# A change to a kernel

A Trainium2 kernel in Tile. Each change is traced through the code before it is run; then its result is given, and at the end why.

## The inputs

From the reference program:

~~~python
kernel_name = 'mk_gnn_preln_d1_gnn_r8_49c34e'
_drawn_inputs = setup_inputs
def setup_inputs(seed: int=0):
    np.random.seed(seed)
    _w = jnp.asarray
    def _rec_inputs():
        import jax
        import jax.numpy as jnp
        _gk = jax.random.key(seed)
        x = -0.000202 + 1 * jax.random.normal(jax.random.fold_in(_gk, 1), (12500, 128), jnp.float32)
        _s = jax.random.randint(jax.random.fold_in(_gk, 2), (200000,), 0, 12500, jnp.int32)
        _d = jax.random.randint(jax.random.fold_in(_gk, 3), (200000,), 0, 12500, jnp.int32)
        _loop = jnp.arange(12500, dtype=jnp.int32)
        src = jnp.concatenate([_s, _d, _loop])
        dst = jnp.concatenate([_d, _s, _loop])
        _o = jnp.argsort(dst, stable=True)
        src = src[_o]
        dst = dst[_o]
        edge_attr_64 = 0.000155561 + 1.00019 * jax.random.normal(jax.random.fold_in(_gk, 11), (412500, 64), jnp.float32)
        return (x, src, dst, edge_attr_64)
    x, src, dst, edge_attr_64 = _rec_inputs()
    def _L0_gnn_setup():
        import jax, jax.numpy as jnp
        import numpy as np
        N_NODES, N_EDGES = (6250, 75000)
        NODE_DIM, EDGE_DIM = (128, 64)
        H, HD = (4, 32)
        key = jax.random.key(seed)
        k = jax.random.split(key, 6)
        node_features = jax.random.normal(k[0], (N_NODES, NODE_DIM), jnp.float32)
        edge_indices = jax.random.randint(k[1], (2, N_EDGES), 0, N_NODES, jnp.int32)
        edge_features = jax.random.normal(k[2], (N_EDGES, EDGE_DIM), jnp.float32)
        W_node = jax.random.normal(k[3], (H * HD, NODE_DIM), jnp.float32) / np.sqrt(NODE_DIM).astype(np.float32)
        W_edge = jax.random.normal(k[4], (H * HD, EDGE_DIM), jnp.float32) / np.sqrt(EDGE_DIM).astype(np.float32)
        a = jax.random.normal(k[5], (H, 3 * HD), jnp.float32)
        return {'node_features': node_features, 'edge_indices': edge_indices, 'edge_features': edge_features, 'W_node': W_node, 'W_edge': W_edge, 'a': a}
    _L0_gnn_all = _L0_gnn_setup()
    _L0_gnn_in = {k: v for k, v in _L0_gnn_all.items() if k in ('W_node', 'W_edge', 'a')}
    del _L0_gnn_all
    return {'x': x, 'src': src, 'dst': dst, 'edge_attr_64': edge_attr_64, 'L0_gnn_W_node': _L0_gnn_in['W_node'], 'L0_gnn_W_edge': _L0_gnn_in['W_edge'], 'L0_gnn_a': _L0_gnn_in['a']}
def setup_inputs(seed=0):
    import zlib
    import numpy as np
    out = dict(_drawn_inputs(seed))
    spreads = {}
    factors = {}
    for name, (base, spread) in spreads.items():
        noise = np.random.default_rng([zlib.crc32(name.encode()), seed]).standard_normal(out[name].shape)
        drawn = base * np.exp(spread * noise) if base else spread * noise
        out[name] = jnp.asarray(drawn.astype(out[name].dtype))
    for name, factor in factors.items():
        out[name] = (out[name] * factor).astype(out[name].dtype)
    return out
~~~

## The kernel

This version passes the check below. Parts that the changes do not touch are left out, as marked.

~~~python
from contextlib import ExitStack
import concourse.bass as bass
import concourse.tile as tile
from concourse import mybir
from concourse.bass import ds
from concourse.masks import make_identity
from concourse._compat import with_exitstack
F32 = mybir.dt.float32
BF16 = mybir.dt.bfloat16
I32 = mybir.dt.int32
U8 = mybir.dt.uint8
AF = mybir.ActivationFunctionType
OP = mybir.AluOpType
AX = mybir.AxisListType
ENG = mybir.EngineType
P = 128
N = 12500
D = 128
E = 412500
K = 64
H = 4
HD = D // H
T = 7
CE = T * P
CT = 2 * T
NCH = -(-E // CE)
LAST = -(-(E - (NCH - 1) * CE) // P)
SB = 4
CB = 2 * SB - 1
NBT = -(-NCH // CB)
ALONE = 4
NSC = -(-(NCH + CB) // 2)
NC2 = NSC * 2
HALF = 4 * P
MB = 2
MC = MB * CB
W = 32
RING = 4
AHEAD = 4
EARLY = 4
NB = -(-N // P)
NQ = NB * (P // W)
GB = 7
XB = 9
LOOSE = 1
XS = 3
RAW = (T * CB, XB)
R = 2 * SB * H
NQT = P // R
AW = HD + 3
HB = HD + 1
HS = AW + 1
ROW = H * HS
RUN = 256
BUF = max(CE, MC * 2 * AW)
BANKS = 2
BIG = 2.0**100
ROWSEMS = 8
NODE = H * 4
LEVELS = 5
RINGS = 8192
EPS = 1e-5
WQ = 50
COUNTED = 24
FIRST = 2
NEXT = 3
HALFROW = 2 * HS
SPAN = NEXT * ROW + HALFROW
def tiles_of(c):
    return 0 if c >= NCH else T if c < NCH - 1 else LAST
def chunk_of(b):
    return min(b * CB, NCH)
def merges():
    pairs = [(b, b + MB - 1) for b in range(0, NBT - ALONE, MB)]
    return pairs + [(b, b) for b in range(len(pairs) * MB, NBT)]
def merge_of(b):
    return next((i, j) for i, j in merges() if i <= b <= j)
def chunks_of(first, last):
    return chunk_of(last + 1) - chunk_of(first)
def base_of(b):
    return sum(4 * n for _, n, behind in parts() if behind < b)
def parts():
    got, b0 = [], 0
    for n in [GB] * (NB // GB - 1) + [GB - GB // 2, GB // 2]:
        last = (b0 + n) * P + 2 * W
        b = next((b for _, b in merges() if chunk_of(b + 1) * CE * N >= last * E), NBT - 1)
        got.append((b0, n, b if b0 + n < NB else NBT - 1))
        b0 += n
    return got
def groups_of(n):
    if n <= 4:
        return [(0, n, 0)]
    return [(0, 4, 0), (n - 4, 4, n - 4)]
# ... lines 94 to 106 left out
):
    nc = tc.nc
    NG = -(-NC2 // P)
    const = ctx.enter_context(tc.tile_pool(name="const", bufs=1))
    dram = ctx.enter_context(tc.tile_pool(name="dram", bufs=1, space=bass.MemoryType.DRAM))
    padded = dram.tile([NB * P + 1, ROW], F32, name="table")
    table = padded[:NB * P, :]
    near = dram.tile([NB * P, H], F32, name="near")
    near_b = near.bitcast(U8).rearrange("n c -> (n c)")
    pens = dram.tile([NC2, CE + 1], F32, name="pens")
    ident = const.tile([P, P], F32, name="ident")
    make_identity(nc, ident)
    rsame = const.tile([P, W], F32, name="rsame")
    tsel = const.tile([P, P // W], F32, name="tsel")
    riota = const.tile([P, W], F32, name="riota")
    nc.gpsimd.iota(riota, pattern=[[1, W]], base=0, channel_multiplier=0,
                   allow_small_or_imprecise_dtypes=True)
    eps = const.tile([P, 1], F32, name="eps")
    nc.gpsimd.memset(eps, EPS)
    rcol = const.tile([P, 1], F32, name="rcol")
    pid_c = const.tile([P, 1], I32, name="pid_c")
    nc.gpsimd.iota(pid_c, pattern=[[0, 1]], base=0, channel_multiplier=1)
    floor = const.tile([P, NC2], F32, name="floor")
    acc = const.tile([P, WQ, AW], F32, name="acc")
    wall = const.tile([P, ROW], F32, name="wall")
    fresh = const.tile([P, 1], I32, name="fresh")
    lastm = const.tile([P, NC2, 2], U8, name="lastm")
    new = const.tile([P, NC2], F32, name="new")
    shared = const.tile([P, NC2], I32, name="shared")
    q0 = shared[0:1, :]
    q_rel = shared[W:W + 1, :]
    least_b = const.tile([1, NBT, CB + 1], I32, name="least_b")
    wa3 = const.tile([P, 2 * SB, R], F32, name="wa3")
    ext = const.tile([P, NG, 3], F32, name="ext")
    bad = const.tile([1, NC2], F32, name="bad")
    left_row = bad[:, :NSC]
    logits = const.tile([P, T, R], F32, name="logits")
    pen_sb = const.tile([R, 2, CE + 1], F32, name="pen_sb")
    total = const.tile([1, 1], I32, name="total")
    marks = const.tile([1, 3, NC2], F32, name="marks")
    lowest, highest, bases = (marks[:, k, :] for k in range(3))
    lw = const.tile([P, CB, W * H], F32, name="lw")
    power = const.tile([P, LEVELS], I32, name="power")
    for k in range(LEVELS):
        nc.vector.memset(power[:, k:k + 1], W >> (k + 1))
    gate = const.tile([P, 1], F32, name="gate")
    carry_m = const.tile([P, 1], F32, name="carry_m")
    carry = const.tile([P, AW - 1], F32, name="carry")
    def open_constants():
        nc.vector.memset(carry, 0.0)
        nc.vector.memset(carry_m, 0.0)
        nc.vector.memset(pen_sb, 0.0)
        nc.vector.memset(logits, 0.0)
    def set_constants():
# ... lines 161 to 166 left out
        for b in range(NBT):
            if b == NBT - 1 or base_of(b + 1) > base_of(b):
                c = chunk_of(b + 1) - 1
                nc.vector.memset(highest[:, c:c + 1], float(base_of(b) + WQ - 2))
        for at in sorted({base_of(b) for b in range(NBT)}):
            of = [b for b in range(NBT) if base_of(b) == at]
            nc.vector.memset(bases[:, chunk_of(of[0]):chunk_of(of[-1] + 1)], float(at))
    near_sems = [tc.alloc_semaphore(f"near{k}") for k in range(2)]
    near_done = [0, 0]
    late_sems, late_done = [tc.alloc_semaphore("late")], [0]
    pen_sems = [tc.alloc_semaphore(f"pen{k}") for k in range(2)]
    pen_done = [0, 0]
    row_sems = [tc.alloc_semaphore(f"rows{k}") for k in range(ROWSEMS)]
    row_done = [0] * ROWSEMS
    indices = ctx.enter_context(tc.tile_pool(name="indices", bufs=AHEAD))
    opening = ctx.enter_context(tc.tile_pool(name="ring0", bufs=1))
    second = ctx.enter_context(tc.tile_pool(name="ring1", bufs=1))
    def index(b):
        t = indices.tile([P, CB, 2, T], I32, name="ends")
        nc.sync.dma_start(t.rearrange("p q w t -> p (q w t)"), ends[:, chunk_of(b) * 2 * T:(chunk_of(b) + CB) * 2 * T])
        return t
    with (
        tc.manual_schedule(),
        tc.tile_pool(name="prep3", bufs=2) as p3,
        tc.tile_pool(name="prep1", bufs=1) as p1,
        tc.tile_pool(name="prep2", bufs=2) as p2,
        tc.tile_pool(name="prep_ps1", bufs=1, space=bass.MemoryType.PSUM) as pp1,
        tc.tile_pool(name="prep_ps", bufs=2, space=bass.MemoryType.PSUM) as pps,
    ):
        early = [index(0)]
        raw = [pool.tile([P, T * CB, ROW], F32, name="hs") for pool in (opening, second)]
        def gather_raw(k):
            for i in range(RAW[k]):
                nc.gpsimd.indirect_dma_start(
                    out=raw[k][:, i, :D], out_offset=None, in_=x[:, :],
                    in_offset=bass.IndirectOffsetOnAxis(ap=early[k][:, i % CB, 0, i // CB:i // CB + 1], axis=0))
        gather_raw(0)
        wn = p1.tile([P, D], F32, name="wn")
        nc.scalar.dma_start(wn, w_node)
        we = p1.tile([P, 2, K], F32, name="we")
        for s in range(2):
            nc.scalar.dma_start(we[:, s, :], w_edge)
        ac = p1.tile([P, 3], F32, name="ac")
        nc.scalar.dma_start(ac, a_col)
        first = p1.tile([P, 1], F32, name="first")
        nc.scalar.activation(first, eps, AF.Sqrt)
        pid = p1.tile([P, 1], I32, name="pid")
        nc.vector.tensor_copy(pid, pid_c)
        pr = p1.tile([P, 2], I32, name="pr")
        nc.vector.tensor_scalar(pr[:, 0:1], pid, W - 1, None, op0=OP.bitwise_and)
        nc.vector.tensor_scalar(pr[:, 1:2], pid, 5, None, op0=OP.arith_shift_right)
        prf = p1.tile([P, 2], F32, name="prf")
# ... lines 219 to 226 left out
        tn = p1.tile([P, NB, H], F32, name="tn")
        loaded = []
        def load_extents():
            for g in range(NG):
                n = min(P, NC2 - g * P)
                dch = p3.tile([P, XB, D], F32, name="xg", bufs=5).rearrange("p b d -> p (b d)")[:, :CE].bitcast(I32)
                nc.sync.dma_start(dch[:n, :], dstc[g * P:g * P + n, :])
                loaded.append(dch)
        def lines():
            t = p3.tile([P, XB, D], F32, name="xg", bufs=5).rearrange("p b d -> p (b d)")
            return t[:, :NC2], t[:, NC2:2 * NC2]
        def extent(g):
            n = min(P, NC2 - g * P)
            dch = loaded[g]
            pen = p3.tile([P, XB, ROW], F32, name="rows", bufs=4).rearrange("p b d -> p (b d)")[:, :CE + 1]
            rise = p3.tile([P, XB, D], F32, name="xg", bufs=5).rearrange("p b d -> p (b d)")[:, :CE - 1].bitcast(I32)
            nc.vector.memset(pen[:, ::CE], -BIG)
            for a, b in ((0, CE // 2), (CE // 2, CE - 1)):
                held = pps.tile([P, CE // 2], F32, name="pt", bufs=3)
# ... lines 246 to 252 left out
        class Rows:
            pass
        sizes = [XS, 2 * XS] + [XB] * 8 + [2 * XS, 2 * XS, XS, NB - 8 * XB - 8 * XS]
        def load_rows(b0, n):
            s = Rows()
            s.b0, s.n, s.rows = b0, n, None
            at = b0 - NB
            if at >= 0:
                s.rows = raw[0][:, at:at + n, :] if at < RAW[0] else raw[1][:, at - RAW[0]:at - RAW[0] + n, :]
                s.x = s.rows[:, :, :D]
                return parted(s)
            full = min(n, (N - b0 * P) // P)
            s.x = p3.tile([P, XB, D], F32, name="xg", bufs=5)
# ... lines 266 to 272 left out
        def parted(s):
            n = s.n
            s.stats = p2.tile([P, XB, 2, 3], F32, name="stats", bufs=5)
            s.units = []
            for i0 in range(0, n, XS):
                u = Rows()
                u.s, u.i0, u.m = s, i0, min(XS, n - i0)
                u.hn = u.hT = None
                s.units.append(u)
            return s
        def measure(u):
            s = u.s
            for i in range(u.i0, u.i0 + u.m):
                nc.vector.bn_stats(s.stats[:, i, :, :].rearrange("p a b -> p (a b)"), s.x[:, i, :])
        def combine(s):
            n = s.n
            tot = p2.tile([P, XB, 2], F32, name="tot", bufs=5)
            nc.vector.tensor_tensor(tot[:, :n, :], s.stats[:, :n, 0, 1:], s.stats[:, :n, 1, 1:], op=OP.add)
            dif = p2.tile([P, XB], F32, name="dif", bufs=5)
            nc.vector.tensor_tensor(dif[:, :n], s.stats[:, :n, 0, 1], s.stats[:, :n, 1, 1], op=OP.subtract)
            nc.vector.scalar_tensor_tensor(dif[:, :n], dif[:, :n], D / 4.0, dif[:, :n], op0=OP.mult, op1=OP.mult)
            nc.vector.tensor_tensor(dif[:, :n], dif[:, :n], tot[:, :n, 1], op=OP.add)
            s.mean2, s.var = tot[:, :n, 0], dif[:, :n]
        def root(s):
            n = s.n
            s.rstd = p2.tile([P, XB], F32, name="rstd", bufs=5)
            nc.scalar.activation(s.rstd[:, :n], s.var, AF.Sqrt, bias=eps, scale=1.0 / D)
        def deviate(s):
            n = s.n
            nc.vector.reciprocal(s.rstd[:, :n], s.rstd[:, :n])
            s.shift = p2.tile([P, XB], F32, name="shift", bufs=5)
            nc.vector.scalar_tensor_tensor(s.shift[:, :n], s.mean2, -0.5, s.rstd[:, :n], op0=OP.mult, op1=OP.mult)
        def of_vector(u):
            return (u.s.b0 + u.i0) // XS % 3 == 0 and u.m == XS
        def normalize(u, own):
            s = u.s
            if u.hn is None:
                u.hn = p2.tile([P, XS, D], F32, name="hn", bufs=4)
            for i in own:
                k = slice(u.i0 + i, u.i0 + i + 1)
                if i or not of_vector(u):
                    nc.scalar.activation(u.hn[:, i, :], s.x[:, k, :].rearrange("p b d -> p (b d)"), AF.Identity,
                                         scale=s.rstd[:, k], bias=s.shift[:, k])
                else:
                    nc.vector.tensor_scalar(u.hn[:, i, :], s.x[:, k, :].rearrange("p b d -> p (b d)"),
                                            s.rstd[:, k], s.shift[:, k], op0=OP.mult, op1=OP.add)
        def turn(u):
            u.pt = pps.tile([P, XS, P], F32, name="pt", bufs=3)
            for i in range(u.m):
                nc.tensor.transpose(u.pt[:, i, :], u.hn[:, i, :], ident)
        def keep_turned(u):
            u.hT = p2.tile([P, XS, P], F32, name="hT", bufs=5)
            nc.vector.tensor_scalar(u.hT[:, :u.m, :], u.pt[:, :u.m, :], 0.0, None, op0=OP.max)
        def project(u):
            u.ph = pps.tile([P, XS, ROW], F32, name="ph")
            for i in range(u.m):
                nc.tensor.matmul(u.ph[:, i, :], u.hT[:, i, :], wall, start=True, stop=True)
        def keep_rows(u):
            s = u.s
            if s.rows is None:
                s.rows = p3.tile([P, XB, ROW], F32, name="rows", bufs=4)
            rows = s.rows[:, u.i0:u.i0 + u.m, :]
            nc.scalar.copy(rows, u.ph[:, :u.m, :])
        def set_ones(u):
            rows = u.s.rows[:, u.i0:u.i0 + u.m, :]
            nc.vector.memset(rows.rearrange("p b (h k) -> p b h k", h=H)[:, :, :, HD:HD + 2], 1.0)
        def write(s):
            nc.scalar.dma_start(table[s.b0 * P:(s.b0 + s.n) * P, :].rearrange("(b p) c -> p b c", p=P),
                                s.rows[:, :s.n, :])
        def keep_logits(s):
            nc.vector.tensor_copy(tn[:, s.b0:s.b0 + s.n, :],
                                  s.rows[:, :s.n, :].rearrange("p b (h k) -> p b h k", h=H)[:, :, :, AW])
        def keep_near():
            pn = pp1.tile([P, H * P], F32, name="pn")[:NB, :].rearrange("p (h i) -> p h i", h=H)
            for h in range(H):
                nc.tensor.transpose(pn[:, h, :], tn[:, :, h], ident)
            turned = p1.tile([NB, P, H], F32, name="turned")
            nc.scalar.copy(turned.rearrange("b p h -> b h p"), pn)
            nc.sync.dma_start(near.rearrange("(b p) h -> b (p h)", p=P), turned.rearrange("b p h -> b (p h)"))
# ... lines 352 to 355 left out
        def load_next():
            s = load_rows(starts[len(groups)], sizes[len(groups)])
            groups.append(s)
            units.extend(s.units)
            if len(groups) == 3:
                early.append(index(1))
                gather_raw(1)
            if len(groups) == tables:
                early.extend(index(b) for b in range(2, AHEAD))
        class Step:
            def __init__(self, engine, busy, lag, behind, rank, emit):
                self.engine, self.busy, self.lag, self.behind, self.rank, self.emit = engine, busy, lag, behind, rank, emit
        def lead_in():
# ... lines 369 to 426 left out
        a_diag = p1.tile([P, 3, H], F32, name="a_diag")
        pw = pp1.tile([P, D], F32, name="pw")
        pa = pp1.tile([P, 2 * H], F32, name="pb")
        wall_h = wall.rearrange("p (h k) -> p h k", h=H)
        def prepare_wall():
            nc.vector.tensor_tensor(a_diag, ac[:, :, None].to_broadcast([P, 3, H]),
                                    tsel[:, None, :].to_broadcast([P, 3, H]), op=OP.mult)
            nc.tensor.transpose(pw, wn, ident)
            nc.tensor.matmul(pa, wn, a_diag[:, 0:2, :].rearrange("p j h -> p (j h)"), start=True, stop=True)
        def set_wall():
            nc.vector.tensor_copy(wall_h[:, :, :HD], pw.rearrange("p (h d) -> p h d", h=H))
            nc.vector.tensor_copy(wall_h[:, :, AW - 1], pa[:, :H])
            nc.vector.tensor_copy(wall_h[:, :, AW], pa[:, H:])
        def edge_matrix():
            pe = pp1.tile([P, H], F32, name="pw")
            nc.tensor.matmul(pe, we.rearrange("p s k -> p (s k)"), a_diag[:, 2, :], start=True, stop=True)
            for s in range(2):
                for j in range(CB):
                    c = 2 * j + s
                    at = (j + (j >= SB)) * R + (c if c < CB else c + 1) % (CB + 1) * H
                    if j == CB // 2:
                        at = CB // 2 * R + (c % CB * H + R if s else (CB - 1) * H)
                    nc.vector.tensor_copy(wa3.rearrange("p j r -> p (j r)")[s * K:(s + 1) * K, at:at + H],
                                          pe[s * K:(s + 1) * K, :])
        def chunk_ranges():
# ... lines 452 to 455 left out
            pb = [pp1.tile([P, H * P], F32, name="pn")[:, :NC2], pp1.tile([P, NC2], F32, name="pb")]
# ... lines 457 to 503 left out
    work = stack.enter_context(tc.tile_pool(name="work", bufs=1))
    rings = [opening, second] + [stack.enter_context(tc.tile_pool(name=f"ring{k}", bufs=1)) for k in range(2, RING)]
    ps = stack.enter_context(tc.tile_pool(name="ps", bufs=1, space=bass.MemoryType.PSUM))
    bank = ps.tile([P, 2 * T * R + W + GB * 4], F32, name="exr")
# ... lines 508 to 511 left out
    more_ps = ps.tile([P, 512], F32, name="more")
    bits_ps = more_ps[:, :LEVELS * T * CB].bitcast(I32).rearrange("p (k i) -> p k i", k=LEVELS)
    here_ps = more_ps[:, LEVELS * T * CB:LEVELS * T * CB + MC * 2].rearrange("p (c j) -> p c j", j=2)
    z_ps = ps.tile([4 * R, CE], F32, name="z")
    sums_ps = ps.tile([P, 4 * RUN], F32, name="pa")
    wide_ps = sums_ps.rearrange("p (g c) -> p g c", g=2)[:, :, :SPAN]
    summed = [0]
    def open_sums():
        summed[0] += 1
        at = summed[0] % 4 * RUN
        return sums_ps[:, at:at + RUN]
    nc.scalar.copy(rows_ps, riota)
    away = work.tile([P, CB * T], I32, name="away")
    pick = work.tile([P, T, CB, W * H // 2], F32, name="pick")
    class Batch:
        pass
    def load(s):
        odd = s.b % 2
        s.eft = work.tile([P, SB, CE], F32, name="eft")
        k0 = (s.c0 + odd) * K
        n = SB - odd
        nc.sync.dma_start(s.eft[:, :n, :], ef[k0:k0 + n * P, :].rearrange("(j p) e -> p j e", p=P))
    def load_near(s):
        _, at = nc.values_load_multi_w_load_instructions(
            least_b[0:1, s.b, :s.chunks], engines=[ENG.SP], min_val=0, max_val=(NB * P - W) * NODE,
            skip_runtime_bounds_check_because="a dst is at most N, and N + W at most NB * P")
        for i, v in enumerate(at):
            by_itself(nc.sync.dma_start(
                lw[:, i, :].bitcast(U8),
                near_b[ds(v, W * NODE)].rearrange("(o c) -> o c", o=1).to_broadcast([P, W * NODE])),
                f"near{s.b}", near_sems, near_done, s.b % 2)
    def spread(s):
        landed(nc.scalar, f"near{s.b}", near_sems, near_done, s.b % 2, lw[:, :, :])
        n = W * H // 2
        s.pick = pick
        if s.b == NBT - 1:
            s.pick = rings[NBT % RING].tile([P, T * CB, ROW], F32, name="hs").rearrange("p i c -> p (i c)")[
                :, :T * CB * n].rearrange("p (t q k) -> p t q k", t=T, q=CB)
        nc.scalar.copy(s.pick[:, :, :s.chunks, :], lw[:, None, :s.chunks, :n].to_broadcast([P, T, s.chunks, n]))
    def choose(s):
        nc.vector.tensor_tensor(
            away.rearrange("p (q t) -> p q t", t=T), s.ends[:, :, 1, :],
            floor[:, s.c0:s.c0 + CB, None].to_broadcast([P, CB, T]), op=OP.subtract)
        nc.vector.tensor_tensor(bits_ps, away[:, None, :].to_broadcast([P, LEVELS, CB * T]),
                                power[:, :, None].to_broadcast([P, LEVELS, CB * T]), op=OP.bitwise_and)
        for k in range(LEVELS):
            n = W * H >> (k + 1)
            bit = bits_ps[:, k, :].rearrange("p (q t) -> p t q", t=T)[:, :, :s.chunks]
            if k:
                more = s.pick[:, :, :s.chunks, n:2 * n]
            else:
                more = lw[:, None, :s.chunks, n:].to_broadcast([P, T, s.chunks, n])
            nc.vector.copy_predicated(s.pick[:, :, :s.chunks, :n], bit[:, :, :, None].to_broadcast([P, T, s.chunks, n]), more)
    def open_rows(s):
        if s.hs is not None:
            return
        s.hs = raw[s.b] if s.b < 2 else rings[s.b % RING].tile([P, T * CB, ROW], F32, name="hs")
    def clear_rows(s):
        s.tiles = []
        for t in range(T):
            for q in range(s.chunks):
                if t >= tiles_of(s.c0 + q):
                    nc.vector.memset(s.hs[:, t * CB + q, :], 0.0)
                if t < tiles_of(s.c0 + q) and t * CB + q >= (RAW[s.b] if s.b < 2 else 0):
                    s.tiles.append((t, q))
    def gather(s, behind=None):
        if behind is not None:
            hold = nc.gpsimd.memset(gate, 0.0)
            tc.add_manual_dep(hold.ins, behind.ins.name,
                              mybir.DependencyInfo(mybir.DependencyClass.Sync, mybir.DependencyReason.DATA))
        for t, q in s.tiles:
            load = nc.gpsimd.indirect_dma_start(
                out=s.hs[:, t * CB + q, :], out_offset=None, in_=table[:, :],
                in_offset=bass.IndirectOffsetOnAxis(ap=s.ends[:, q, 0, t:t + 1], axis=0))
            if s.b == NBT - 1 and t >= EARLY:
                by_itself(load, "late", late_sems, late_done, 0)
            else:
                by_itself(load, f"rows{s.b}", row_sems, row_done, s.b % ROWSEMS)
    def by_itself(load, group, sems, done, k):
        load.then_inc(sems[k], 16)
        done[k] += 16
        tc.add_to_no_dep_group(group, load.ins)
        tc.no_tile_sem_insts.add(load.ins.name)
    def landed(engine, group, sems, done, k, *what):
        wait = engine.wait_ge(sems[k], done[k], synchronizes=[engine.lower_ap(w) for w in what])
        if what:
            tc.declare_no_dep(wait.ins, group=group, reason="the semaphore counts these loads")
        tc.declare_fence(wait.ins, group=group)
        return wait.ins
    def load_pen(s):
        s.pen = pen_sb[:, s.b % 2, :]
        rows = pens[s.c0:s.c0 + CB, :]
        by_itself(nc.sync.dma_start(s.pen[:CB * H, :], rows[:, None, :].to_broadcast([CB, H, CE + 1])),
                  f"pen{s.b}", pen_sems, pen_done, s.b % 2)
    def own_half(s, product):
        tc.add_to_no_dep_group(f"z{s.b}", product.ins)
        return product
    def on_half(s, step):
        tc.declare_no_dep(step.ins, group=f"z{s.b + 1}", reason="the next batch has other partitions")
        tc.add_manual_dep(step.ins, s.made.ins.name, mybir.DependencyInfo(mybir.DependencyClass.Sync, mybir.DependencyReason.DATA))
    def begin(s):
        at = s.b % 4 * R
        s.z = z_ps[at:at + R, :]
        for part in (slice(0, HALF), slice(HALF, CE)):
            if s.b % 2 == 0:
                own_half(s, nc.tensor.matmul(z_ps[at:at + 2 * R, part], wa3[:, NEXT:NEXT + 2, :].rearrange("p j r -> p (j r)"),
                                             s.eft[:, NEXT, part], start=True, stop=False, skip_group_check=True))
            for j in range(NEXT):
                s.made = own_half(s, nc.tensor.matmul(
                    s.z[:, part], wa3[:, j + s.b % 2 * (SB + 1), :], s.eft[:, j, part],
                    start=False, stop=(j == NEXT - 1), skip_group_check=True))
    def mark(s):
        if s.b < NBT - 1:
            s.hot = work.tile([P, T, CB, W], F32, name="hot", bufs=2)
        else:
            s.hot = work.tile([P, SB, CE], F32, name="eft").rearrange("p j e -> p (j e)")[
                :, :T * CB * W].rearrange("p (t q r) -> p t q r", q=CB, r=W)
        dk = work.tile([P, CB * T], I32, name="dk")
        dst = s.ends[:, :, 1, :]
        nc.vector.tensor_scalar(dk.rearrange("p (q t) -> p q t", t=T), dst, W - 1, None, op0=OP.bitwise_and)
        far = work.tile([P, CB * T], F32, name="far")
        nc.vector.tensor_scalar(far, away, float(W), float(W), op0=OP.is_ge, op1=OP.mult)
        key = work.tile([P, T * CB], F32, name="key")
# ... lines 635 to 638 left out
    def weigh(s):
        last = EARLY * CB if s.b == NBT - 1 else T * CB
        s.fence = landed(nc.vector, f"rows{s.b}", row_sems, row_done, s.b % ROWSEMS,
               s.hs[:, RAW[1] if s.b == 1 else 0:last, :],
               *([s.ends[:, :, :, :]] if s.b < NBT - 1 else [])) if s.b else None
        open_weights(s)
        if s.b < NBT - 1:
            landed(nc.vector, f"pen{s.b}", pen_sems, pen_done, s.b % 2, s.pen)
        weigh_part(s, 0, EARLY if s.b == NBT - 1 else T)
    def open_weights(s):
        s.zst = work.tile([P, T, R], F32, name="zst")
        s.att = work.tile([P, BUF], F32, name="a")[:R, :CE]
        s.up = ps.tile([P, BANKS * 512], F32, name="up")[:R, :CE]
        s.m = work.tile([P, BUF], F32, name="m")[:R, :CE]
        s.both = work.tile([P, 2, T, R], F32, name="both")
    def weigh_part(s, t0, t1):
        zst, att, up, m, both = s.zst, s.att, s.up, s.m, s.both
        own = s.hs.rearrange("p (t q) (h k) -> p t q h k", t=T, h=H)[:, t0:t1, :s.chunks, :, AW - 1]
        e0, e1 = t0 * P, t1 * P
        def grouped(what, g):
            return what.rearrange("r (t g i) -> r g t i", g=NQT, i=R)[:, g, t0:t1, :]
        nc.vector.tensor_tensor(logits[:, t0:t1, :s.chunks * H].rearrange("p t (q h) -> p t q h", h=H),
                                own, s.pick[:, t0:t1, :s.chunks, :H], op=OP.add)
        nc.vector.transpose(zst[:, t0:t1, :].rearrange("p t i -> p (t i)"),
                            logits[:, t0:t1, :].rearrange("p t i -> p (t i)"))
        for g in range(NQT):
            on_half(s, nc.vector.tensor_tensor(grouped(up, g), grouped(s.z, g),
                                               zst[g * R:(g + 1) * R, t0:t1, :], op=OP.add))
        z = s.z[:, e0:e1]
        nc.vector.tensor_scalar(att[:, e0:e1], up[:, e0:e1], 0.2, None, op0=OP.mult)
        on_half(s, nc.vector.tensor_tensor(z, up[:, e0:e1], att[:, e0:e1], op=OP.max))
        on_half(s, nc.vector.tensor_tensor_scan(up[:, e0:e1], s.pen[:, e0:e1], z, 0.0, op0=OP.add, op1=OP.max))
        mp = m[:, e0:e1]
        nc.vector.tensor_tensor_scan(mp[:, ::-1], s.pen[:, e1:e0:-1], up[:, e0:e1][:, ::-1], 0.0, op0=OP.add, op1=OP.max)
        on_half(s, nc.vector.tensor_tensor(att[:, e0:e1], z, mp, op=OP.subtract))
        for g in range(NQT):
            nc.scalar.activation(both[g * R:(g + 1) * R, 0, t0:t1, :], grouped(att, g), AF.Exp)
        for g in range(NQT):
            nc.vector.scalar_tensor_tensor(both[g * R:(g + 1) * R, 1, t0:t1, :], grouped(s.pen[:, 1:], g), -1.0 / BIG,
                                           grouped(up, g), op0=OP.mult, op1=OP.mult)
        if t1 - t0 == T:
            nc.vector.transpose(both_ps.rearrange("p w t r -> p (w t r)"), both.rearrange("p w t r -> p (w t r)"))
        else:
            for w in range(2):
                nc.vector.transpose(both_ps[:, w, t0:t1, :].rearrange("p t r -> p (t r)"),
                                    both[:, w, t0:t1, :].rearrange("p t r -> p (t r)"))
        nc.vector.tensor_copy(own, both_ps[:, 1, t0:t1, :s.chunks * H].rearrange("p t (q h) -> p t q h", h=H))
    spans = ((0, EARLY), (EARLY, T))
    def sum_part(s, t0, t1):
        pa = open_sums()
        got = pa[:, :s.chunks * AW].rearrange("p (q d) -> p d q", d=AW)
        held = [min(tiles_of(s.c0 + q), t1) for q in range(s.chunks)]
        for q in range(s.chunks):
            if held[q] <= t0:
                nc.vector.memset(got[:, :, q], 0.0)
        for q in range(s.chunks):
            if held[q] > t0:
                multiply(s, q, t0, held[q])
                add_up(s, pa, q, t0, held[q])
        return got
    def first_part(s):
        landed(nc.vector, f"pen{s.b}", pen_sems, pen_done, s.b % 2, s.pen)
        nc.vector.memset(s.pen[:, EARLY * P:EARLY * P + 1], -BIG)
        s.breaks = work.tile([P, s.chunks, len(spans)], F32, name="breaks")
        nc.vector.memset(s.breaks, 0.0)
        nc.vector.tensor_copy(s.breaks[:, :, 0], new[:, s.c0:s.c0 + s.chunks])
        weigh(s)
        s.first = sum_part(s, *spans[0])
    def second_part(s):
        places = columns(s.c0, s.chunks)
        landed(nc.vector, "late", late_sems, late_done, 0, s.hs[:, EARLY * CB:, :], s.ends[:, :, :, :])
        open_weights(s)
        weigh_part(s, *spans[1])
        r = work.tile([P, AW * (MC + 1)], F32, name="r")
        r = r[:, :AW * (len(spans) * s.chunks + 1)].rearrange("p (d c) -> p d c", d=AW)
        nc.scalar.copy(r[:, :, 1::len(spans)], s.first)
        got = sum_part(s, *spans[1])
        wrap_up(s.b - 1)
        nc.scalar.copy(r[:, :, 2::len(spans)], got)
        return r, s.breaks, places
    def multiply(s, q, t0, t1):
        rows = s.hs.rearrange("p (t q) (h k) -> p q t h k", q=CB, h=H)[:, q, t0:t1, :, :HB]
        nc.vector.tensor_tensor(
            rows, rows, ex_ps[:, t0:t1, q * H:(q + 1) * H, None].to_broadcast([P, t1 - t0, H, HB]), op=OP.mult)
    def add_up(s, pa, q, t0, t1):
        for t in range(t0, t1):
            for h in range(H):
                scattered[s.b] = nc.tensor.matmul(
                    pa[h * W:(h + 1) * W, q * AW:(q + 1) * AW], s.hot[:, t, q, :],
                    s.hs[:, t * CB + q, h * HS:h * HS + AW],
                    start=(t == t0), stop=(t == t1 - 1), tile_position=(0, h * W))
    def scatter(s):
        flat = s.hs.rearrange("p i c -> p (i c)")
        blocks = flat.rearrange("p (t x k) -> p t x k", t=T, k=HS)
        for t0, t1 in ((0, FIRST), (FIRST, T)):
            rows = blocks[:, t0:t1, :, :HB]
            nc.vector.tensor_tensor(
                rows, rows, ex_ps[:, t0:t1, :CB * H, None].to_broadcast([P, t1 - t0, CB * H, HB]), op=OP.mult)
            for t in range(t0, t1):
                for g in range(2):
                    at = (t * CB + g * NEXT) * ROW + g * HALFROW
                    scattered[s.b] = nc.tensor.matmul(
                        wide_ps[:, g, :], s.hot[:, t, g * NEXT:g * NEXT + SB, :].rearrange("p q r -> p (q r)"),
                        flat[:, at:at + SPAN], start=(t == 0), stop=(t == T - 1))
                    if s.fence:
                        tc.declare_no_dep(scattered[s.b].ins, s.fence, reason="DVE's products are behind that wait")
    merged, scattered = {}, {}
    def collect(s):
        first, last = merge_of(s.b)
        n = chunks_of(first, last)
        if s.b == first:
            r = work.tile([P, AW * (MC + 1)], F32, name="r")
            merged[first] = r[:, :AW * (n + 1)].rearrange("p (d c) -> p d c", d=AW),
        r = merged[first][0].rearrange("p d c -> p c d")
        at = 1 + s.c0 - chunk_of(first)
# ... lines 754 to 760 left out
    def near_columns():
        nc.vector.tensor_tensor(q_rel[:, :NCH], q0[:, :NCH], bases[:, :NCH], op=OP.subtract)
        nc.vector.tensor_scalar(q_rel[:, :NCH], q_rel[:, :NCH], 0.0, float(WQ - 2), op0=OP.max, op1=OP.min)
    def shift_sums(n, done, engine):
        keep = min(WQ - 4 * n, NQ - 4 * done)
        nc.vector.tensor_copy(acc[:, :keep, :], acc[:, 4 * n:4 * n + keep, :])
        engine.memset(acc[:, keep:, :], 0.0)
    def columns(c, k):
        _, got = nc.values_load_multi_w_load_instructions(
            q_rel[0:1, c:c + k], engines=[ENG.DVE], min_val=0, max_val=WQ - 2,
            skip_runtime_bounds_check_because="near_columns keeps them from 0 to WQ - 2")
        return got
    def merge(c0, count, r, breaks=None, got=None):
# ... lines 774 to 778 left out
        up = ps.tile([P, BANKS * 512], F32, name="up")
# ... lines 780 to 782 left out
        run = work.tile([P, MC + 1], F32, name="run")
        nc.vector.tensor_copy(run[:, 0:1], carry_m)
        mc = work.tile([P, MC], F32, name="mc")
# ... lines 786 to 790 left out
        dif = work.tile([P, 2, MC], F32, name="dif")
# ... lines 792 to 805 left out
        val = work.tile([P, CE], F32, name="up")[:, :flat].rearrange("p (d c) -> p d c", d=AW - 1)
# ... lines 807 to 823 left out
    def count_windows():
        far = work.tile([P, NG], I32, name="far")
        nc.vector.tensor_tensor(far, ext[:, :, 2], ext[:, :, 0], op=OP.subtract)
        nc.vector.tensor_scalar(far, far, 5, None, op0=OP.arith_shift_right)
        more = work.tile([P, NG], F32, name="more")
        nc.vector.tensor_copy(more, far)
        row = more_ps[:1, :NC2]
        for g in range(NG):
            n = min(P, NC2 - g * P)
            nc.tensor.matmul(row[:, g * P:g * P + n], more[:n, g:g + 1], ident[:n, :n], start=True, stop=True)
        return row
    def add_windows(row):
        both = work.tile([1, NC2], F32, name="both")
        nc.vector.tensor_tensor(both, row, bad, op=OP.add)
        late_f = work.tile([1, 1], F32, name="late_f")
# ... lines 839 to 843 left out
        sum_f = work.tile([1, 1], F32, name="sum_f")
        nc.vector.tensor_reduce(sum_f, left_row, AX.X, OP.add)
        nc.vector.tensor_tensor(both, q0, lowest, op=OP.is_lt)
        more_f = work.tile([1, 1], F32, name="more_f")
# ... lines 848 to 854 left out
    held_x = {}
    def by_head(what, b0, n):
        return what[:, 4 * b0 * HD:4 * (b0 + n) * HD].rearrange("p (q d) -> p q d", d=HD)
    def load_part(pool, b0, n, xg=None):
        if xg is None:
            xg = pool.tile([P, GB * 4, HD], F32, name="xg")
        nc.sync.dma_start(xg[:, :4 * n, :], by_head(xh, b0, n))
        return xg
    def finish(pool, em, b0, n, sums):
# ... lines 864 to 868 left out
        rest = pool.tile([P, GB * 4], F32, name="rest")[:, :n * 4]
# ... lines 870 to 873 left out
        wgt = pool.tile([P, BUF], F32, name="a")[:, :GB * 4 * HD].rearrange("p (q d) -> p q d", d=HD)
# ... lines 875 to 878 left out
        def store():
            nc.sync.dma_start(by_head(out, b0, n), xg[:, :4 * n, :])
        return store
    batches = {}
    def batch(b):
        if b not in batches:
            s = batches[b] = Batch()
            s.b = b
            s.hs = None
            s.c0 = chunk_of(b)
            s.chunks = chunk_of(b + 1) - s.c0
        return batches[b]
    stores = []
    def close(s):
        first, last = merge_of(s.b)
        if s.b != last:
            return
        put_together(first, last)
        if last != NBT - 2:
            wrap_up(last)
    def put_together(first, last):
        merge(chunk_of(first), chunks_of(first, last), *merged.pop(first))
    def wrap_up(last):
        for b0, n, behind in parts():
            if behind == last:
                at = 4 * b0 - base_of(last)
                stores.append(finish(work, em_ps, b0, n, acc[:, at:at + 4 * n, :]))
        if last < NBT - 1 and base_of(last + 1) > base_of(last):
            shift_sums((base_of(last + 1) - base_of(last)) // 4, base_of(last + 1) // 4,
                       nc.gpsimd if last == NBT - 2 else nc.vector)
    with tc.manual_schedule():
# ... lines 910 to 986 left out
        kept = rings[(NBT - 2) % RING].tile([P, T * CB, ROW], F32, name="hs").rearrange("p i c -> p (i c)")[
            :, :GB * D].rearrange("p (q d) -> p q d", d=HD)
        for b0, n, behind in parts():
# ... lines 990 to 998 left out
    work = stack.enter_context(tc.tile_pool(name="rest", bufs=1))
    ps = stack.enter_context(tc.tile_pool(name="rest_ps", bufs=1, space=bass.MemoryType.PSUM))
    everything = work.tile([P, NQ * AW], F32, name="everything")
    full = everything.rearrange("p (q d) -> p q d", d=AW)
    def window():
        down = work.tile([1, NSC], F32, name="down")
        nc.gpsimd.iota(down, pattern=[[-1, NSC]], base=NSC, channel_multiplier=0,
                       allow_small_or_imprecise_dtypes=True)
        neg_big = work.tile([P, 1], F32, name="neg_big")
        nc.vector.memset(neg_big, -BIG)
        ones = work.tile([1, P], F32, name="ones")
        nc.vector.memset(ones, 1.0)
        rsum = work.tile([P, P // W, W], F32, name="rsum")
        nc.vector.tensor_copy(rsum, rsame[:, None, :].to_broadcast([P, P // W, W]))
        tn = work.tile([P, NB, H], F32, name="tn")
        nc.sync.dma_start(tn, near.rearrange("(b p) h -> p b h", p=P))
        tq = work.tile([P, NQ], F32, name="tq")
        for s in range(P // W):
            ptn = ps.tile([P, NB], F32, name="pz")
# ... lines 1018 to 1022 left out
        zero = work.tile([P, 1], F32, name="zero")
# ... lines 1024 to 1026 left out
        hit = work.tile([1, NSC], F32, name="hit")
        nc.vector.scalar_tensor_tensor(hit, left_row, 0.0, down, op0=OP.is_gt, op1=OP.mult)
        first = work.tile([1, 1], F32, name="first")
        nc.vector.tensor_reduce(first, hit, AX.X, OP.max)
        sel = work.tile([1, NSC], F32, name="sel")
        nc.vector.tensor_scalar(sel, down, first, None, op0=OP.is_equal)
        got = work.tile([1, 3], F32, name="got")
        lows = ps.tile([P, 512], F32, name="pz")[:1, :NC2]
# ... lines 1035 to 1037 left out
        base = work.tile([1, NC2], F32, name="base")
        nc.vector.tensor_scalar(base, lows, -float(W), None, op0=OP.add)
        rows = [base.rearrange("p (s c) -> p s c", c=2)[:, :, c] for c in range(2)]
# ... lines 1041 to 1044 left out
        start = work.tile([1, 2], F32, name="start")
        nc.vector.scalar_tensor_tensor(start, got[:, 0:1].to_broadcast([1, 2]), float(W), got[:, 1:3],
                                       op0=OP.mult, op1=OP.add)
        none = work.tile([1, 1], F32, name="none")
        nc.vector.tensor_scalar(none, first, 0.0, 1e6, op0=OP.is_equal, op1=OP.mult)
        nc.vector.tensor_scalar(start, start, none, None, op0=OP.add)
        vals = work.tile([1, 3], I32, name="vals")
        nc.vector.tensor_scalar(first, first, -1.0, float(NSC), op0=OP.mult, op1=OP.add)
        nc.vector.tensor_scalar(vals[:, 0:1], first, float(NSC - 1), None, op0=OP.min)
        low = work.tile([1, 2], F32, name="low")
# ... lines 1055 to 1060 left out
        eft = work.tile([P, CE], F32, name="eft")
        nc.sync.dma_start(eft, ef.rearrange("(s p) e -> s p e", p=P)[ds(sc, 1), :, :].rearrange("o p e -> p (o e)"))
        by_step = ends.rearrange("p (s c w t) -> p s c w t", c=2, w=2, t=T)
        src_w = work.tile([P, CT], I32, name="src_w")
        dw = work.tile([P, CT], I32, name="dst_w")
# ... lines 1066 to 1068 left out
        hs = work.tile([P, CT, ROW], F32, name="hs")
# ... lines 1070 to 1074 left out
        pst = ps.tile([P, 2], F32, name="pz")
        nc.tensor.matmul(pst, ones, start, start=True, stop=True)
        stc = work.tile([P, 2], F32, name="stc")
        nc.vector.tensor_copy(stc, pst)
        rel = work.tile([P, 2, T], F32, name="rel")
        nc.vector.tensor_tensor(rel, dw.rearrange("p (c t) -> p c t", c=2),
                                stc[:, :, None].to_broadcast([P, 2, T]), op=OP.subtract)
        far = work.tile([P, 2, T], F32, name="far")
# ... lines 1083 to 1086 left out
        key_w = work.tile([P, CT], F32, name="key_w")
        nc.vector.tensor_tensor(key_w, far.rearrange("p c t -> p (c t)"), dw, op=OP.add)
        sti = work.tile([P, 2], I32, name="sti")
        nc.vector.tensor_copy(sti, stc)
        nc.vector.tensor_scalar(sti, sti, W - 1, None, op0=OP.bitwise_and)
        rem = work.tile([P, 2], F32, name="rem")
        nc.vector.tensor_copy(rem, sti)
        mask = work.tile([P, 2, 2], F32, name="mask")
        nc.vector.tensor_scalar(mask[:, :, 0], rem, rcol, None, op0=OP.is_le)
        nc.vector.tensor_scalar(mask[:, :, 1], rem, rcol, None, op0=OP.is_gt)
        hmask = work.tile([P, 2, H, 2], F32, name="hmask")
        nc.vector.tensor_tensor(hmask, mask[:, :, None, :].to_broadcast([P, 2, H, 2]),
                                tsel[:, None, :, None].to_broadcast([P, 2, H, 2]), op=OP.mult)
        hot = work.tile([P, CT, W], F32, name="hot")
        nc.vector.tensor_tensor(hot, riota[:, None, :].to_broadcast([P, CT, W]),
                                key_w[:, :, None].to_broadcast([P, CT, W]), op=OP.is_equal)
        pen = work.tile([P, CT, W], F32, name="pen")
        nc.scalar.activation(pen, hot, AF.Identity, scale=BIG, bias=neg_big)
        pz = ps.tile([P, CE], F32, name="pz2")
        for part in (slice(0, HALF), slice(HALF, CE)):
            nc.tensor.matmul(pz[:W, part], wa3[:, 0, :], eft[:, part], start=True, stop=True)
        ze = work.tile([W, CE], F32, name="ze")
        nc.vector.tensor_copy(ze, pz[:W, :])
        pzt = ps.tile([P, T, W], F32, name="pz")
        for t in range(T):
            nc.tensor.transpose(pzt[:, t, :], ze[:, t * P:(t + 1) * P], ident[:W, :W])
        z = work.tile([P, CT, H], F32, name="z")
# ... lines 1114 to 1118 left out
        pt = ps.tile([P, 4, P], F32, name="pt")
# ... lines 1120 to 1122 left out
        hot_t = work.tile([P, 4, P], F32, name="hot_t")
        nc.scalar.copy(hot_t, pt)
        fade = work.tile([P, 2, 2], F32, name="fade")
        d = work.tile([P, 2, 2, H, 2], F32, name="d")
        for c in range(2):
            g = work.tile([P, T, H, W], F32, name="g")
# ... lines 1129 to 1131 left out
            pg = ps.tile([P, T * P], F32, name="pg")
            for i in range(T):
                nc.tensor.transpose(pg[:, i * P:(i + 1) * P], g[:, i, :, :].rearrange("p h r -> p (h r)"), ident)
            zmax = work.tile([P, 1], F32, name="zmax")
# ... lines 1136 to 1138 left out
            u = work.tile([P, 2], F32, name="u")
            nc.vector.scalar_tensor_tensor(u, tt, zmax, mask[:, c, :], op0=OP.add, op1=OP.mult)
            tm = work.tile([P, 2, 2], F32, name="tm")
# ... lines 1142 to 1148 left out
        dr = work.tile([P, 2, 2 * H], F32, name="dr")
        nc.vector.tensor_reduce(dr, d.rearrange("p c k h j -> p c (k h) j"), AX.X, OP.add)
        pe = ps.tile([P, CT + 2, 2 * H], F32, name="pe")
# ... lines 1152 to 1154 left out
        bd = work.tile([P, 2, 4, 2 * H], F32, name="bd")
# ... lines 1156 to 1162 left out
        att = work.tile([P, CT, H], F32, name="att")
# ... lines 1164 to 1169 left out
        pa = ps.tile([P, 2, ROW], F32, name="pa")
        pas = work.tile([P, 2, ROW], F32, name="pas")
        t2 = ps.tile([P, 2, AW], F32, name="pt")
# ... lines 1173 to 1185 left out
        for c in range(2):
            sums = full[:, ds(q[c], 2), :AW - 1]
            t3 = work.tile([P, 2, AW - 1], F32, name="t3")
# ... lines 1189 to 1193 left out
        rest = work.tile([1, 1], F32, name="left")
        nc.vector.tensor_reduce(rest, left_row, AX.X, OP.max)
        done = work.tile([1, 1], I32, name="done")
        nc.vector.tensor_scalar(done, rest, 0.0, None, op0=OP.is_le)
        rounds = nc.values_load(done[0:1, 0:1], min_val=0, max_val=1)
        with tc.For_i(0, rounds, 1):
            for b0, n, behind in parts():
                if behind == NBT - 1:
                    held_x[b0] = load_part(work, b0, n, kept)
                store = finish(work, ps.tile([P, GB * 4], F32, name="pz"), b0, n,
# ... lines 1204 to 1211 left out
def kernel(x, src, dst, edge_attr_64, L0_gnn_W_node, L0_gnn_W_edge, L0_gnn_a):
# ... lines 1213 to 1215 left out
    def padded(v, fill):
        full = np.full((NC2 * CE,) + v.shape[1:], fill, v.dtype)
        full[:E] = v
        return full
# ... lines 1220 to 1238 left out
    args = [nc.dram_tensor(f"in_{k}", v.shape, mybir.dt.from_np(v.dtype), kind="ExternalInput").ap()
            for k, v in arrays.items()]
    args.append(nc.dram_tensor("out_0", (P, NQ * HD), F32, kind="ExternalOutput").ap())
# ... lines 1242 to 1246 left out
~~~

## The check

Each version is built for the chip and then run in the instruction-level simulator with its race detector on. The run must end, and the outputs must be finite and agree with the reference within bounds. A version can fail by a data race, a semaphore race, a deadlock, NaN or inf, wrong values, a read of memory that it has not written, or a refusal by the build. The simulator fills memory that was never written with NaN and refuses most reads of bytes that still belong to an earlier tile. Tile gives a tile its slot at its first write; tiles of one tag take their slots in the order in which the code first writes them, while other ready work may be reordered; a deadlock over slots is found when the kernel is built.

## Change 1, to the kernel above

~~~diff
--- before.py
+++ after.py
@@ -60,6 +60,7 @@
 LEVELS = 5
 RINGS = 8192
 EPS = 1e-5
+OPEN = 5
 WQ = 50
 COUNTED = 24
 FIRST = 2
@@ -178,6 +179,7 @@
     pen_done = [0, 0]
     row_sems = [tc.alloc_semaphore(f"rows{k}") for k in range(ROWSEMS)]
     row_done = [0] * ROWSEMS
+    issued = []
     indices = ctx.enter_context(tc.tile_pool(name="indices", bufs=AHEAD))
     opening = ctx.enter_context(tc.tile_pool(name="ring0", bufs=1))
     second = ctx.enter_context(tc.tile_pool(name="ring1", bufs=1))
@@ -185,6 +187,23 @@
         t = indices.tile([P, CB, 2, T], I32, name="ends")
         nc.sync.dma_start(t.rearrange("p q w t -> p (q w t)"), ends[:, chunk_of(b) * 2 * T:(chunk_of(b) + CB) * 2 * T])
         return t
+    def by_itself(load, group, sems, done, k):
+        load.then_inc(sems[k], 16)
+        done[k] += 16
+        tc.add_to_no_dep_group(group, load.ins)
+        tc.no_tile_sem_insts.add(load.ins.name)
+    def landed(engine, group, sems, done, k, *what):
+        wait = engine.wait_ge(sems[k], done[k], synchronizes=[engine.lower_ap(w) for w in what])
+        if what:
+            tc.declare_no_dep(wait.ins, group=group, reason="the semaphore counts these loads")
+        tc.declare_fence(wait.ins, group=group)
+        return wait.ins
+    def in_turn():
+        if len(issued) >= OPEN:
+            nc.gpsimd.wait_ge(*issued[-OPEN])
+    def counted(load, group, sems, done, k):
+        by_itself(load, group, sems, done, k)
+        issued.append((sems[k], done[k]))
     with (
         tc.manual_schedule(),
         tc.tile_pool(name="prep3", bufs=2) as p3,
@@ -197,9 +216,12 @@
         raw = [pool.tile([P, T * CB, ROW], F32, name="hs") for pool in (opening, second)]
         def gather_raw(k):
             for i in range(RAW[k]):
-                nc.gpsimd.indirect_dma_start(
+                in_turn()
+                load = nc.gpsimd.indirect_dma_start(
                     out=raw[k][:, i, :D], out_offset=None, in_=x[:, :],
                     in_offset=bass.IndirectOffsetOnAxis(ap=early[k][:, i % CB, 0, i // CB:i // CB + 1], axis=0))
+                g = k * -(-RAW[0] // XB) + i // XB
+                counted(load, f"raw{g}", row_sems, row_done, g)
         gather_raw(0)
         wn = p1.tile([P, D], F32, name="wn")
         nc.scalar.dma_start(wn, w_node)
@@ -258,7 +280,11 @@
             s.b0, s.n, s.rows = b0, n, None
             at = b0 - NB
             if at >= 0:
-                s.rows = raw[0][:, at:at + n, :] if at < RAW[0] else raw[1][:, at - RAW[0]:at - RAW[0] + n, :]
+                k, i = (0, at) if at < RAW[0] else (1, at - RAW[0])
+                s.rows = raw[k][:, i:i + n, :]
+                g = k * -(-RAW[0] // XB) + i // XB
+                landed(nc.vector, f"raw{g}", row_sems, row_done, g,
+                       s.rows, *([early[k][:, :, :, :]] if i + n == RAW[k] else []))
                 s.x = s.rows[:, :, :D]
                 return parted(s)
             full = min(n, (N - b0 * P) // P)
@@ -580,24 +606,14 @@
             tc.add_manual_dep(hold.ins, behind.ins.name,
                               mybir.DependencyInfo(mybir.DependencyClass.Sync, mybir.DependencyReason.DATA))
         for t, q in s.tiles:
+            in_turn()
             load = nc.gpsimd.indirect_dma_start(
                 out=s.hs[:, t * CB + q, :], out_offset=None, in_=table[:, :],
                 in_offset=bass.IndirectOffsetOnAxis(ap=s.ends[:, q, 0, t:t + 1], axis=0))
             if s.b == NBT - 1 and t >= EARLY:
-                by_itself(load, "late", late_sems, late_done, 0)
+                counted(load, "late", late_sems, late_done, 0)
             else:
-                by_itself(load, f"rows{s.b}", row_sems, row_done, s.b % ROWSEMS)
-    def by_itself(load, group, sems, done, k):
-        load.then_inc(sems[k], 16)
-        done[k] += 16
-        tc.add_to_no_dep_group(group, load.ins)
-        tc.no_tile_sem_insts.add(load.ins.name)
-    def landed(engine, group, sems, done, k, *what):
-        wait = engine.wait_ge(sems[k], done[k], synchronizes=[engine.lower_ap(w) for w in what])
-        if what:
-            tc.declare_no_dep(wait.ins, group=group, reason="the semaphore counts these loads")
-        tc.declare_fence(wait.ins, group=group)
-        return wait.ins
+                counted(load, f"rows{s.b}", row_sems, row_done, s.b % ROWSEMS)
     def load_pen(s):
         s.pen = pen_sb[:, s.b % 2, :]
         rows = pens[s.c0:s.c0 + CB, :]
~~~

### Trace

1. The diff, hunk by hunk.
 - `OPEN = 5` is a new constant.
 - `issued = []` is a new Python list, beside `row_sems` (8 semaphores) and `row_done`.
 - `by_itself` and `landed` move above the preparation block with unchanged text. `in_turn` (a gpsimd wait) and `counted` (`by_itself` plus an append) are new.
 - `gather_raw` gets a gpsimd wait before each load, an increment of `row_sems[g]`, and group `raw{g}`. Tile's own semaphores no longer cover these loads into `raw[k]`.
 - `load_rows` gets a vector wait on `row_sems[g]` that covers `s.rows` and, for the last group of each k, `early[k]`.
 - `gather` gets `in_turn()` per load and `counted` in place of `by_itself`. The old definitions there are deleted.

2. Are all names defined before use? `gather_raw(0)` runs right after `raw`, and `by_itself`, `landed`, `in_turn` and `counted` now stand above the `with`. `load_near`, `load_pen`, `spread` and `weigh` find the moved functions in the same enclosing function. `early[k]` exists when `gather_raw(k)` runs: `early = [index(0)]` precedes k=0, and `early.append(index(1))` precedes k=1. This closes.

3. Do the indices g stay in range and agree? CB = 7 and T = 7, so `RAW = (49, 9)` and XB = 9. `-(-49 // 9)` = 6. For k=0, i=0 gives g=0, i=8 gives 0, i=9 gives 1, i=24 gives 2, i=45..48 give 5. For k=1, i=0..8 give g=6. ROWSEMS is 8, so 0..6 fit. Totals: g=0..4 reach 144 each, g=5 reaches 4*16 = 64, g=6 reaches 144. `landed` reads `row_done[g]` when it is traced. `gather_raw(0)` has then added everything for g 0..5, and `gather_raw(1)` runs when there are 3 groups, before any group with `at >= 0`. The target values are complete. The raw entries of the list of starts are in left-out lines; groups of 9, 9, 9, 9, 9, 4 and 9 would match these indices.

4. Do consumers of the raw rows wait? `measure` reads `s.x` on vector behind the vector wait, which names `s.rows` in `synchronizes`. `normalize` on scalar needs `s.rstd`, which comes from vector statistics after that wait. `keep_rows` overwrites `s.rows` on scalar after `u.ph`, further down the same chain. The index tile is covered by `[early[k][:, :, :, :]] if i + n == RAW[k]`: 45 + 4 = 49, and 0 + 9 = 9. At g=5 the earlier groups' vector waits have already passed, so, of the raw gathers, every reader of `early[0]` has finished. This closes by the new `landed` call.

5. Does `synchronizes` on `s.rows` touch unwritten bytes? ROW = 4*36 = 144 and the gather writes columns 0..127. The wait only names an access pattern for ordering and moves no data. Columns 128..143 are written by `keep_rows` before use. No arithmetic reads them earlier.

6. Can a gpsimd wait hang? `in_turn` waits for `issued[-5]`, which is always a load already placed earlier on the same gpsimd queue. The semaphore values only grow in the printed lines. Each raw load depends on an index load from the sync queue and on older gathers. The vector waits depend on those loads only. No cycle appears.

7. Which increments can meet the waits of `in_turn`? Trip by trip on `row_sems[0]`:
 - i=0..4: `len(issued)` is 0..4, so there is no wait. Five loads are issued with targets 16, 32, 48, 64 and 80, all on semaphore 0.
 - i=5: `nc.gpsimd.wait_ge(sems[0], 16)`. Loads 0..4 may all be in flight. They can add 80 in all, and the wait asks for 16.
 - i=6: the wait is for 32, with loads 1..5 possibly open.
 - i=8: the wait is for 64, with loads 3..7 possibly open.
 - i=14: `issued[-5]` is load 9, so the wait is on semaphore 1 for 16, while loads 10..13 also increment semaphore 1.
 Does something order load 1's increments behind load 0's completion? Both come from the gpsimd queue. The Trainium skill, in its DMA page, says each of 16 engines posts its own +1, that an intermediate value does not tell which data landed, and that two DMAs in flight on one semaphore can fill each other's count. Load 0 may lack its +1 from engine 15 while engine 0 has posted for loads 0 and 1, and the sum is 16. Nothing printed stands between the two loads: the first wait comes only before load 5. So the wait for 16 can be met by different increments. The suspicion holds.

8. Did the earlier code have such waits? Its waits were all `landed` with `done[k]`, the total of everything issued on that semaphore so far. Such a count can be reached only when every load has landed. The last batch's later rows even have their own semaphore `late`, so the wait for the first EARLY tiles is not a partial count. The new waits are the first that use intermediate totals with later increments open.

9. The same pattern in `gather`. Batch 2 has 49 loads on semaphore 2, which starts at 144 from raw group 2. Before its sixth load the wait is for 144 + 16 = 160, with loads 1..4 of that batch open. Batch 1 starts at 144 on semaphore 1 and places 40 loads, ending at 784. In the last batch (66 batches, b=65, semaphore 1) the loads from t = 4 on use `late`, and the sixth of those waits for 16 on it with four others open. Every batch from 1 on repeats the fault.

10. A second place: is raw group g's vector wait ordered before batch g's increments of the same semaphore? Batch gathers wait for `table`, and raw groups with `b0 >= NB` need not feed `table`. The order between the two sits in left-out lines of `lead_in` and the main schedule, so it stays open and does not carry the verdict.

11. Is there data damage? The throttle protects no data; consumers use the full counts in `landed`. Even if an `in_turn` wait passes early, the values stay right. So wrong values and a data race are not the expected failure. The new waits add no memory and no operand of an illegal kind.

12. Weighing. The ambiguous wait of step 7 is met first, at the sixth raw load, and on every schedule where five loads are open. The open point in step 10 would be the same kind of fault. The remaining doubt is whether the detector takes loads of one software queue as ordered in their increments; if it does, nothing else found here stops the version. The forecast is a semaphore race at the gpsimd wait for 16 on `rows0`.

Verdict before the run: it fails with a semaphore race (chance of passing: 30 in 100).

### Result

The version failed with a semaphore race.

~~~text
SemaphoreRace: Pool (I-149) waits for semaphore $105 rows0 >= 16, which can be met by Pool (I-134) (incremented it to 16) and also by Pool (I-146) (incremented it to 80): on hardware the wait may pass after either.
~~~

## Trying a fix

Step 7 found this fault. The wait for `rows0` >= 16 is `issued[-5]` before raw load 5, while loads 0 to 4 can bring the semaphore to 80; steps 8 and 9 give the cure, full counts, and the other places, all reached through `in_turn`.

~~~diff
--- before.py
+++ after.py
@@ -200,6 +200,9 @@
         return wait.ins
     def in_turn():
-        if len(issued) >= OPEN:
-            nc.gpsimd.wait_ge(*issued[-OPEN])
+        if issued and len(issued) % OPEN == 0:
+            group = issued[-OPEN:]
+            for i, (sem, count) in enumerate(group):
+                if i == OPEN - 1 or group[i + 1][0] is not sem:
+                    nc.gpsimd.wait_ge(sem, count)
     def counted(load, group, sems, done, k):
         by_itself(load, group, sems, done, k)
~~~

After every fifth load Pool waits for the last target of each semaphore in those five, so never more than OPEN loads are open. Each target is then everything issued on its semaphore, and later increments stand behind the wait. That also puts a batch's increments behind those of the raw group on the same semaphore, step 10's open point. A block may span two semaphores, and both are waited for. The remaining risk is a hidden fault in the raw groups' vector waits, whose starts are left out. Chance of passing: 77 in 100.

The patched version passed the check.

The pass confirms that the run-end waits leave no ambiguous count on Pool; the version was not run on a chip. The patch cures the fault but over-orders: the sixth load now waits for all five before it instead of the oldest, so the rolling overlap is given up, while the bound of `OPEN` loads stays. All the partial waits came from `in_turn`, so no other place is left to mend. The run does not test the raw groups' vector waits alone.

## Why change 1 failed

A wait for a partial count is sound only if the loads it does not count are ordered after it or after the counted increments. The message shows a wait that breaks this rule; the Trainium skill's DMA page gives the mechanism: each engine posts its own +1, so open loads fill one another's count. Before the change these lines had only full-count waits.

On a chip the throttle could pass early. In the printed code it guards no data: consumers wait for full counts, and the kernel before the change had no such wait and passed. No lost value follows from this pair (not run).

The trace in hindsight. The forecast was right, and step 7 decided it. The result settles step 12's doubt: this checker does not take loads of one software queue as ordered in their increments. Step 3's claim that `gather_raw(1)` runs before any raw group and step 4's "every reader of `early[0]` has finished" rest on left-out lines. Step 10 missed that `in_turn` itself gives the order already in the failing version: before raw load 22, `issued[-5]` is load 17, so Pool waits for 144 on semaphore 1, which is all that raw group 1 adds, and batch 1 is issued behind that wait. The last load of every raw group is waited for in the same way, and a batch placed behind that wait adds its increments after the counted ones; only the place of the batches in the schedule is left out. The patched version keeps that order, since Pool waits for a raw group's full count before it issues the later batch on that semaphore. Step 9's partial waits are gone there too.

To carry over. When a throttle waits for the k-th of several DMAs, check whether a later DMA already issued adds to the same semaphore; a partial count is sound only where every increment it does not count is ordered after the wait or after the counted ones.
